# A change to a kernel

A Trainium2 kernel in raw Bass. Each change is traced through the code before it is run; then its result is given, and at the end why.

## The inputs

The reference program's inputs, by name, type and shape:

~~~text
L0_attn_x: float32 [1, 2048, 256]
L0_ffn_Wg: float32 [8, 256]
L0_ffn_W1: float32 [896, 256]
L0_ffn_W2: float32 [256, 896]
L0_ffn_W3: float32 [896, 256]
L0_ffn_A1: float32 [8, 32, 256]
L0_ffn_B1: float32 [8, 896, 32]
L0_ffn_A2: float32 [8, 32, 896]
L0_ffn_B2: float32 [8, 256, 32]
L0_ffn_A3: float32 [8, 32, 256]
L0_ffn_B3: float32 [8, 896, 32]
L1_attn_w_qkv: float32 [768, 256]
L1_attn_w_o: float32 [256, 256]
L1_ffn_gate_weight: float32 [32, 256]
L1_ffn_gate_up_proj: float32 [32, 192, 256]
L1_ffn_down_proj: float32 [32, 256, 96]
~~~

## The kernel

This version passes the check below. Parts that the changes do not touch are left out, as marked.

~~~python
from contextlib import ExitStack
import concourse.bass as bass
import concourse.bacc as bacc
from concourse import mybir
import numpy as np
F32, F32R, BF16, U32 = mybir.dt.float32, mybir.dt.float32r, mybir.dt.bfloat16, mybir.dt.uint32
ALU = mybir.AluOpType
ACT = mybir.ActivationFunctionType
AX_X = mybir.AxisListType.X
P = 128
T, H = 2048, 256
NT = T // P
NB, BLK = 4, 512
TPB = BLK // P
NC = H // P
F, FT = 896, 896 // P
E0, R0 = 8, 32
# ... lines 18 to 29 left out
PARTS = ((1, 0), (0, 1), (0, 0))
class Signal:
    def __init__(self, sem, events, by=1):
        self.sem, self.by = sem, by
        self.at = {e: n + 1 for n, e in enumerate(events)}
    def after(self, event):
        return self.sem, self.by * self.at[event]
# ... lines 37 to 43 left out
def build(nc, x_tm, x_fm, w13_d, a13_d, b13_d, w2a2_d, b2_d, wg0_d, wqkv_d, wo_d, wg1_d, wgu_d, wdn_d,
          ident_d, identb_d, trimax_d, triexp_d, iota_d, out_d):
    with ExitStack() as ctx:
        def sem(name):
            return ctx.enter_context(nc.semaphore(name))
        def sig(name, events, by=1):
            return Signal(sem(name), list(events), by)
        base = (nc.sbuf_base + 31) // 32 * 32
        cursor = [base]
        def at(name, shape, dt, offset=None):
            size = int(np.prod(shape[1:])) * (2 if dt == BF16 else 4)
            if offset is None:
                offset = cursor[0]
            cursor[0] = (offset + size + 31) // 32 * 32
            return nc.alloc_sbuf_tensor_at(name, list(shape), dt, offset=offset)
        x = at("x", [P, NT, H], F32)
        ident = at("ident", [P, P], F32)
        identb = at("identb", [P, P], BF16)
# ... lines 62 to 69 left out
        R = cursor[0]
        xtb = at("xtb", [P, 2, NC, BLK], F32R, R)
        w13 = at("w13", [P, 2, NC, 2, F], F32R)
        a13 = at("a13", [P, 2, NC, 2, E0 * R0], F32R)
        b13 = at("b13", [P, 2, NC, 2, F], F32R)
        w2a2 = at("w2a2", [P, 2, FT, 2 * H], F32R)
        b2 = at("b2", [P, 2, NC, H], F32R)
        wg0 = at("wg0", [P, NC, E0], F32)
        MA = cursor[0]
        ma = at("ma", [P, 2, 2, 2, NC, BLK], F32R)
        silu0 = at("silu0", [P, 2, BLK], F32)
# ... lines 81 to 94 stand in the diff
        rw0 = at("rw0", [P, 2, TPB], F32)
        x2 = at("x2", [P, 2, 2, 3, BLK], F32R)
        B_END = cursor[0]
        g_part = at("g_part", [P, 2, NC, BLK], F32R, MA)
        xt_in = at("xt_in", [P, NC, T], F32, MA)
        att = at("att", [P, NC, H], F32)
        attn = at("attn", [P, NC, H], F32)
        att_t = at("att_t", [P, NC, H], F32)
        nmax_a = at("nmax_a", [P, NC], F32)
        sum_a = at("sum_a", [P, NC], F32)
        rec_a = at("rec_a", [P, NC], F32)
        w13_raw = at("w13_raw", [P, NC, 2, F], F32)
        a13_raw = at("a13_raw", [P, NC, 2, E0 * R0], F32)
        b13_raw = at("b13_raw", [P, NC, 2, F], F32)
        w2a2_raw = at("w2a2_raw", [P, FT, 2 * H], F32)
# ... lines 110 to 117 left out
        probs = at("probs", [P, 4, 2, BLK], F32)
        PR = cursor[0] - 4 * 2 * BLK * 4
        usum = at("usum", [P, BLK], F32)
# ... lines 121 to 163 left out
        ps = nc.alloc_psum_tensor("ps", [P, 8, 512], F32)
# ... lines 165 to 168 left out
        w0_in = {n: sem(f"w0_in_{n}") for n in ("w13", "a13", "b13", "w2a2", "b2")}
# ... lines 170 to 190 left out
        turned_hi = sig("turned_hi", turns)
        turned_lo = sig("turned_lo", turns)
        bb = range(NB)
# ... lines 194 to 208 stand in the diff
        jks = [(b, j, k) for b in bb for j in range(FT) for k in range(3)]
        x2_full = sig("x2_full", jks)
        x2_hi = sig("x2_hi", jks)
        x2_lo = sig("x2_lo", jks)
        down0 = sig("down0", [(b, j) for b in bb for j in range(FT)])
        bc2 = [(b, c) for b in bb for c in range(NC)]
        g_full = sig("g_full", bc2)
        g_hi = sig("g_hi", bc2)
        g_lo = sig("g_lo", bc2)
        out0 = sig("out0", bb)
        bt = [(b, t) for b in bb for t in range(TPB)]
        out0_read = sig("out0_read", bt)
# ... lines 221 to 223 left out
        bm = [(b, m) for b in bb for m in range(4)]
# ... lines 225 to 234 left out
        first_in = [sem(f"first_in{b}") for b in bb]
        stack_in = [sem(f"stack_in{i}") for i in range(2)]
        max_in = [sem(f"max_in{b}") for b in bb]
# ... lines 238 to 282 left out
        logits1 = sig("logits1", bb)
        lg1_shift = sig("lg1_shift", range(2))
        prob_exp = sig("prob_exp", range(2))
        ce_wide = sig("ce_wide", bb)
        ce_ps = sig("ce_ps", bb)
        ce_sb = sig("ce_sb", bb)
# ... lines 289 to 299 left out
        h_lo = sig("h_lo", hjt)
        down1 = sig("down1", hj)
        acc_read = sig("acc_read", [(hf, t) for hf in range(2) for t in range(8)])
# ... lines 303 to 309 stand in the diff
        def tail_turn(r):
            n = r - last_round
            return n // 5 if n >= 0 and n % 5 == 0 and n // 5 < NB - 1 else None
# ... lines 313 to 319 left out
        def _(sp_):
            for b in range(NB):
                sp_.dma_start(x[:, TPB * b:TPB * (b + 1), :], x_tm[:, TPB * b:TPB * (b + 1), :]).then_inc(x_in[b], 16)
            sp_.dma_start(ident[:, :], ident_d).then_inc(consts_in, 16)
            sp_.dma_start(identb[:, :], identb_d).then_inc(consts_in, 16)
# ... lines 325 to 328 left out
            for n, raw, src in (("w13", w13_raw, w13_d), ("a13", a13_raw, a13_d), ("b13", b13_raw, b13_d), ("w2a2", w2a2_raw, w2a2_d),
                                ("b2", b2_raw, b2_d)):
                sp_.dma_start(raw.ap(), src).then_inc(w0_in[n], 16)
            sp_.dma_start(wg0[:, :, :], wg0_d).then_inc(lora_in, 16)
            sp_.wait_ge(*out0_read.after((NB - 1, TPB - 1)))
# ... lines 334 to 381 left out
        def _(pool):
            steps_done = [0]
            def settle(ins):
                steps_done[0] += 1
                ins.then_inc(pool_step, 1)
                pool.wait_ge(pool_step, steps_done[0])
            pool.memset(half_neg[:, :], -0.5).then_inc(pool_const, 1)
            pool.wait_ge(pool_const, 1)
            def rstd(st, b):
                pool.wait_ge(*var_ready.after((st, b)))
                pool.tensor_tensor(ln_rstd[:, b % 2, :], ln_var[:, b % 2, :], half_neg[:, :], ALU.pow) \
                    .then_inc(rstd_ready.sem, 1)
            def max_rows(g, qb):
                n = round_no[g, qb]
                pool.wait_ge(*max_lo.after((g, qb)))
                for h in range(GH):
                    for part in range(2):
                        row = MROW + part
                        pool.dma_start(stack[row:row + 1, g % 2, 0, h, BLK * qb:BLK * (qb + 1)].bitcast(F32)
                                       .rearrange("a (t q) -> a t q", q=P),
                                       mrow[TPB * h:TPB * (h + 1), n % 2, part, :].bitcast(F32)) \
                            .then_inc(max_in[qb], 16)
# ... lines 404 to 410 stand in the diff
                pool.memset(row_fill[:, i, :].bitcast(F32), float(i)).then_inc(fill_ready, 1)
            for i in range(2):
                if i:
# ... lines 414 to 423 left out
            for b in range(NB):
                rstd("C", b)
            for hf in range(2):
                for j in range(JT):
                    n = hj_no(hf, j)
                    pool.wait_ge(*wd_hi.after((hf, j)))
                    settle(pool.tensor_tensor(gu[:, n % 3, 1, :, :, :].rearrange("p a b c -> p (a b c)"),
# ... lines 431 to 433 left out
                    pool.tensor_tensor(dn[:, n % 3, 1, :], dn_raw[:, n % 3, :], dn[:, n % 3, 0, :].bitcast(F32),
                                       ALU.subtract).then_inc(wd_lo.sem, 1)
                    if hf and j == 3:
                        for b in range(2):
                            rstd("D", b)
            for b in range(2, NB):
                rstd("D", b)
        @block.scalar
        def _(act):
            def copy(out, in_):
                return act.activation(out, in_, ACT.Copy)
# ... lines 445 to 448 left out
            def turn_hi(st, b, dst):
                for c in range(NC):
                    act.wait_ge(*turned.after((st, b, c)))
                    copy(dst[:, 0, c, :] if st == "B" else dst[:, 0, c, BLK * b:BLK * (b + 1)], ps[:, turn_bank(st, b, c), :]) \
                        .then_inc(turned_hi.sem, 1)
            for n, raw, part in (("w13", w13_raw, w13), ("a13", a13_raw, a13), ("b13", b13_raw, b13), ("w2a2", w2a2_raw, w2a2),
                                 ("b2", b2_raw, b2)):
                act.wait_ge(w0_in[n], 16)
                copy(part[:, 0], raw.ap()).then_inc(w0_hi.sem, 1)
# ... lines 458 to 471 stand in the diff
                act.activation(exp0[:, :], gap0[:, :], ACT.Exp).then_inc(gap_exp.sem, 1)
                widen(b, ("mask0", "mask1"))
                if b:
# ... lines 475 to 484 stand in the diff
                    elif b:
                        act.wait_ge(*down0.after((b - 1, FT - 1)))
                    for k in range(2):
                        act.wait_ge(*mlp_ps.after((b, j, k)))
# ... lines 489 to 498 stand in the diff
            act.wait_ge(wqkv_in, 16)
            copy(wqkv[:, 0, :, :], wqkv_raw[:, :, :]).then_inc(wqkv_hi, 1)
            for b in range(NB):
                turn_hi("C", b, xtc)
                for m in range(4):
                    n = 4 * b + m
# ... lines 505 to 507 left out
                    copy(qk_out[:, n % 2, 0, :], ps[:, m, :]).then_inc(qk_hi.sem, 1)
                for t in range(TPB * b, TPB * (b + 1)):
                    act.wait_ge(*v_ps.after(t))
                    act.wait_ge(v_ones, 1)
                    copy(vaug[:, 0:NT * HEADS * VW].rearrange("p (t h d) -> p t h d", t=NT, d=VW)[:, t, :, 0:HD],
                         ps[:, 4 + t % 2, 0:H].rearrange("p (h d) -> p h d", d=HD)).then_inc(v_ready.sem, 1)
            for s, (g, qb, kt) in enumerate(real):
                off = max(0, kt - TPB * qb) * P
                for p in range(2):
# ... lines 517 to 519 left out
                    act.activation(probs[:, (2 * s + p) % 4, :, off:BLK], ps[:, 2 * p:2 * p + 2, off:BLK], ACT.Exp,
                                   scale=float(HD) ** -0.5).then_inc(exp_done.sem, 1)
                if (g, qb, kt) == (NG - 1, NB - 2, 0):
                    act.wait_ge(wo_in, 16)
                    copy(wo[:, 0, :, :], wo_raw[:, :, :]).then_inc(wo_hi, 1)
                    act.wait_ge(wg1_in, 16)
                    copy(wg1[:, 0, :, :], wg1_raw[:, :, :]).then_inc(wg1_hi, 1)
# ... lines 527 to 529 left out
            def weights_hi(hf, j):
# ... lines 531 to 536 left out
                copy(dn[:, n % 3, 0, :], dn_raw[:, n % 3, :]).then_inc(wd_hi.sem, 1)
            def wide_weights(hf):
                for b in range(2 * hf, 2 * hf + 2):
                    act.wait_ge(*ce_ps.after(b))
                    copy(ce_bc[:, BLK * b:BLK * (b + 1)], ps[:, b % 2, :]).then_inc(ce_sb.sem, 1)
# ... lines 542 to 550 left out
            for i, (hf, j, tb) in enumerate(hjt):
# ... lines 552 to 561 left out
                copy(hpart[:, n % 2, tb, 0, :], hfull[:, tb, :]).then_inc(h_hi.sem, 1)
# ... lines 563 to 565 left out
        def _(dve):
            done = [0]
            def step(ins):
                done[0] += 1
                ins.then_inc(dve_step, 1)
            def settle():
                dve.wait_ge(dve_step, done[0])
            def low(out, full, hi):
                return dve.tensor_tensor(out, full, hi.bitcast(F32), ALU.subtract)
            def layer_norm(st, b, n_prior=None):
# ... lines 576 to 583 left out
                dve.tensor_scalar(ln_var[:, q, :], ln_mv[:, q, :, 1], EPS, None, ALU.add).then_inc(var_ready.sem, 1)
# ... lines 585 to 605 left out
            for b in range(NB):
                for t in range(TPB * b, TPB * (b + 1)):
                    dve.wait_ge(*mix_ready.after(t))
                    dve.tensor_tensor(x[:, t, :], ps[:, 4 + t % 4, 0:H], x[:, t, :], ALU.add).then_inc(mix_read.sem, 1)
                dve.wait_ge(*mix_read.after(TPB * (b + 1) - 1))
                layer_norm("A", b)
                if b == 0:
                    for n, raw, part in (("w13", w13_raw, w13), ("a13", a13_raw, a13), ("b13", b13_raw, b13), ("w2a2", w2a2_raw, w2a2),
                                         ("b2", b2_raw, b2)):
                        dve.wait_ge(*w0_hi.after(n))
                        low(part[:, 1], raw.ap(), part[:, 0]).then_inc(w0_ready.sem, 1)
            def turn_lo(st, b, dst):
                for c in range(NC):
                    dve.wait_ge(*turned_hi.after((st, b, c)))
                    if st == "B":
                        out, hi = dst[:, 1, c, :], dst[:, 0, c, :]
                    else:
                        out, hi = (dst[:, i, c, BLK * b:BLK * (b + 1)] for i in (1, 0))
                    low(out, ps[:, turn_bank(st, b, c), :], hi).then_inc(turned_lo.sem, 1)
            def masks(b):
                dve.wait_ge(*logits0.after(b))
                step(dve.tensor_copy(lg0[:, :, :].rearrange("p t e -> p (t e)"), ps[:, 0, 0:TPB * E0]))
                settle()
                for t in range(TPB):
                    step(dve.max(top0[:, t, :], lg0[:, t, :]))
                settle()
                for t in range(TPB):
                    step(dve.max_index(idx0[:, t, :], top0[:, t, :], lg0[:, t, :]))
                dve.tensor_tensor(gap0[:, :], top0[:, :, 1], top0[:, :, 0], ALU.subtract).then_inc(gap_ready.sem, 1)
                settle()
                step(dve.tensor_copy(idx0f[:, :, :], idx0[:, :, 0:2]))
                settle()
                for k in range(2):
                    step(dve.tensor_tensor(mask0[:, k, :, :], iota[:, None, 0:E0].broadcast_to([P, TPB, E0]),
                                           idx0f[:, :, k:k + 1].broadcast_to([P, TPB, E0]), ALU.is_equal))
                settle()
                step(dve.tensor_tensor(mdiff[:, :, :], mask0[:, 1, :, :], mask0[:, 0, :, :], ALU.subtract))
# ... lines 643 to 650 stand in the diff
                step(dve.tensor_scalar(den0[:, :], exp0[:, :], 1.0, None, ALU.add))
                settle()
                step(dve.reciprocal(rw0[:, 0, :], den0[:, :]))
                settle()
# ... lines 655 to 677 stand in the diff
                    dve.tensor_tensor(x2f[:, c, :], x2u[:, 0, :], x2u[:, 1, :], ALU.add).then_inc(g_full.sem, 1)
                    dve.wait_ge(*g_full.after((b, c)))
                for c in range(NC):
                    dve.wait_ge(*g_hi.after((b, c)))
                    low(g_part[:, 1, c, :], x2f[:, c, :], g_part[:, 0, c, :]).then_inc(g_lo.sem, 1)
            def residual(b):
                dve.wait_ge(*out0.after(b))
                for t in range(TPB):
                    xt = x[:, TPB * b + t, :]
                    dve.tensor_tensor(xt, ps[:, 6 + t // 2, H * (t % 2):H * (t % 2 + 1)], xt, ALU.add) \
                        .then_inc(out0_read.sem, 1)
            turn_lo("B", 0, xtb)
            for b in range(NB):
                masks(b)
# ... lines 692 to 716 stand in the diff
                        dve.wait_ge(*silu_ready.after((b, j, k)))
# ... lines 718 to 724 stand in the diff
                            dve.wait_ge(*x2_hi.after((b, j, 0)))
                            low(x2[:, slot, 1, 0, :], x2f[:, 0, :], x2[:, slot, 0, 0, :]).then_inc(x2_lo.sem, 1)
# ... lines 727 to 734 stand in the diff
                    dve.wait_ge(*x2_hi.after((b, j, 1)))
# ... lines 736 to 749 stand in the diff
            layer_norm("B", NB - 1)
            dve.wait_ge(*ln_ready.after(("B", NB - 1)))
            dve.memset(vaug[:, :], 1.0).then_inc(v_ones, 1)
            dve.wait_ge(wqkv_hi, 1)
            low(wqkv[:, 1, :, :], wqkv_raw[:, :, :], wqkv[:, 0, :, :]).then_inc(wqkv_ready, 1)
            for b in range(NB):
                turn_lo("C", b, xtc)
                for m in range(4):
                    n = 4 * b + m
                    dve.wait_ge(*qk_hi.after((b, m)))
                    low(qk_out[:, n % 2, 1, :], ps[:, m, :], qk_out[:, n % 2, 0, :]).then_inc(qk_lo.sem, 1)
            def turned_max(g, qb):
# ... lines 762 to 768 left out
                low(mrow[:, n % 2, 1, :], ps[0:GH * TPB, 7, 0:P], mrow[:, n % 2, 0, :]).then_inc(max_lo.sem, 1)
# ... lines 770 to 778 left out
            def attention_residual(t):
                dve.wait_ge(*proj_ps.after(t))
                dve.tensor_tensor(x[:, t, :], ps[:, proj_bank(t), 0:H], x[:, t, :], ALU.add).then_inc(proj_read.sem, 1)
# ... lines 782 to 784 left out
            for s in range(n_steps):
# ... lines 786 to 813 left out
                if 0 <= r < len(real):
                    if real[r] == (NG - 1, NB - 2, 0):
                        dve.wait_ge(wo_hi, 1)
                        low(wo[:, 1, :, :], wo_raw[:, :, :], wo[:, 0, :, :]).then_inc(wo_ready, 1)
                        dve.wait_ge(wg1_hi, 1)
                        low(wg1[:, 1, :, :], wg1_raw[:, :, :], wg1[:, 0, :, :]).then_inc(wg1_ready, 1)
# ... lines 820 to 937 left out
        def _(pe):
            def product(out, pairs, first=True, last=True, **more):
                n, todo = 0, len(pairs) * len(PARTS)
                for lhs, rhs in pairs:
                    for i, k in PARTS:
                        n += 1
                        mm = pe.matmul(out, lhs(i), rhs(k), start=first and n == 1, stop=last and n == todo, **more)
                return mm
            def turn(st, b, src):
                for c in range(NC):
                    for t in range(TPB):
                        mm = pe.transpose(ps[:, turn_bank(st, b, c), P * t:P * (t + 1)], src[:, TPB * b + t, P * c:P * (c + 1)],
                                          ident[:, :])
                    mm.then_inc(turned.sem, 1)
            for t in range(NT):
                if t % TPB == 0:
                    pe.wait_ge(x_in[t // TPB], 16)
                for c in range(NC):
                    mm = pe.matmul(ps[:, c, 0:H], x[:, t, P * c:P * (c + 1)], x[:, t, :], start=t == 0, stop=t == NT - 1)
                    if t == NT - 1:
                        mm.then_inc(energy_ready.sem, 1)
            pe.wait_ge(consts_in, 80)
            for j in range(NC):
                for c in range(NC):
                    if j == 0:
                        pe.wait_ge(*att_norm.after(c))
                    mm = pe.transpose(ps[:, 2 + j, P * c:P * (c + 1)], attn[:, c, P * j:P * (j + 1)], ident[:, :])
                mm.then_inc(att_tps.sem, 1)
            pe.wait_ge(xfm_in, 16)
            pe.wait_ge(*att_tsb.after(NC - 1))
            for t in range(NT):
                if t >= 4:
                    pe.wait_ge(*mix_read.after(t - 4))
                for j in range(NC):
                    mm = pe.matmul(ps[:, 4 + t % 4, 0:H], xt_in[:, j, P * t:P * (t + 1)], att_t[:, j, :],
                                   start=j == 0, stop=j == NC - 1)
                mm.then_inc(mix_ready.sem, 1)
            pe.wait_ge(lora_in, 16)
            def logits(b):
                for c in range(NC):
                    pe.wait_ge(*turned_lo.after(("B", b, c)))
                for t in range(TPB):
                    n = 0
                    for c in range(NC):
                        for i in (1, 0):
                            mm = pe.matmul(ps[:, 0, E0 * t:E0 * (t + 1)],
                                           xtb[:, i, c, P * t:P * (t + 1)].bitcast(F32), wg0[:, c, :],
                                           start=n == 0, stop=n == 3)
                            n += 1
                mm.then_inc(logits0.sem, 1)
# ... lines 988 to 996 stand in the diff
                    product(ps[:, w, :],
                            [(lambda i, c=c: w13[:, i, c, w, P * j:P * (j + 1)], lambda k, c=c: xtb[:, k, c, :])
                             for c in range(NC)], True, False, skip_group_check=True)
# ... lines 1000 to 1006 stand in the diff
                                 False, True, skip_group_check=True)
                mm.then_inc(mlp_ps.sem, 1)
# ... lines 1009 to 1017 stand in the diff
                for t in range(TPB):
                    mm = product(ps[:, 6 + t // 2, H * (t % 2):H * (t % 2 + 1)],
                                 [(lambda i: x2[:, slot, i, 2, P * t:P * (t + 1)], lambda q: w2a2[:, q, j, 0:H])],
                                 j == 0 and t % 2 == 0, False, skip_group_check=True)
                mm.then_inc(down0.sem, 1)
            def lora_out(b):
                for c in range(NC):
                    pe.wait_ge(*g_lo.after((b, c)))
                for t in range(TPB):
                    mm = product(ps[:, 6 + t // 2, H * (t % 2):H * (t % 2 + 1)],
                                 [(lambda i, c=c: g_part[:, i, c, P * t:P * (t + 1)], lambda q, c=c: b2[:, q, c, :])
                                  for c in range(NC)], False, True, skip_group_check=True)
                mm.then_inc(out0.sem, 1)
            pe.wait_ge(*ln_ready.after(("A", 0)))
            turn("B", 0, x)
            logits(0)
            for b in range(NB):
                widen(b, ("mask0", "mask1"))
                pe.wait_ge(*wide_sb.after((b, "mask1")))
                if b == 0:
                    pe.wait_ge(*w0_ready.after("w13"))
# ... lines 1039 to 1045 stand in the diff
                    pe.wait_ge(*w0_ready.after("a13"))
                for w in range(2):
                    for c in range(NC):
# ... lines 1049 to 1055 stand in the diff
                        pe.wait_ge(*x2_full.after((b, j - 1, 1)))
# ... lines 1057 to 1086 stand in the diff
                pe.wait_ge(*ln_ready.after(("B", b)))
                if b:
                    for c in range(NC):
# ... lines 1090 to 1092 left out
                for m in range(4):
                    if b:
                        pe.wait_ge(*qk_lo.after((b - 1, m)))
                    product(ps[:, m, :],
                            [(lambda i, c=c: wqkv[:, i, c, P * m:P * (m + 1)],
                              lambda k, c=c: xtc[:, k, c, BLK * b:BLK * (b + 1)]) for c in range(NC)]) \
                        .then_inc(qk_ps.sem, 1)
                for t in range(TPB * b, TPB * (b + 1)):
                    if t >= 2:
                        pe.wait_ge(*v_ready.after(t - 2))
                    product(ps[:, 4 + t % 2, 0:H],
# ... lines 1104 to 1108 left out
            def score_units(s, first, last):
                for u in units_at[s][first:last] if s < len(units_at) else []:
# ... lines 1111 to 1121 left out
                    mm = pe.matmul(ps[:, 4 + n % 2, 0:width], stack[:, g % 2, 0, h, P * qt:P * (qt + 1)],
                                   stack[:, g % 2, 1, h, BLK * kb:BLK * kb + width], start=True, stop=not last)
                    if last:
                        mm = pe.matmul(ps[:, 4 + n % 2, width - P:width], identb[:, :], trimax[:, :],
                                       start=False, stop=True)
                    mm.then_inc(scored.sem, 1)
            def values(r):
# ... lines 1129 to 1134 left out
                for h in range(GH):
                    v0 = (kt * HEADS + GH * g + h) * VW
                    mm = pe.matmul(ps[32 * h:32 * (h + 1), 6, off:BLK], vaug[:, v0:v0 + 32],
                                   probs[:, (2 * r + h // 2) % 4, h % 2, off:BLK],
                                   start=kt == 0, stop=kt == TPB * (qb + 1) - 1, skip_group_check=True)
                mm.then_inc(pv_done.sem, 1)
# ... lines 1141 to 1155 left out
            for s in range(n_steps):
# ... lines 1157 to 1163 left out
                for p in range(2):
                    score_units(s, p, p + 1)
                    if 0 <= r < len(real):
                        if r:
                            pe.wait_ge(*exp_done.after((r - 1, p)))
                        for h in (2 * p, 2 * p + 1):
                            mm = pe.matmul(ps[:, h, off:BLK], stack[:, g % 2, 1, h, P * kt:P * (kt + 1)],
                                           stack[:, g % 2, 0, h, BLK * qb + off:BLK * (qb + 1)],
                                           start=True, stop=not diag)
                            if diag:
                                mm = pe.matmul(ps[:, h, off:off + P], identb[:, :], triexp[:, :],
                                               start=False, stop=True)
                        mm.then_inc(st_ready.sem, 1)
# ... lines 1177 to 1180 left out
                if s in max_at:
# ... lines 1182 to 1184 left out
                    pe.transpose(ps[0:GH * TPB, 7, 0:P], nmx[:, n % 2, :], ident[:, :]).then_inc(max_turned.sem, 1)
                if s in out_at:
                    pe.wait_ge(*u_copied.after(out_at[s]))
                    misc_free(pe, ("out", out_at[s]))
                    for t in range(TPB):
                        mm = pe.transpose(ps[:, 7, P * t:P * (t + 1)], usum[:, P * t:P * (t + 1)], ident[:, :])
                    mm.then_inc(u_turned.sem, 1)
# ... lines 1192 to 1206 left out
            def logits1_of(b):
                pe.wait_ge(*turned_lo.after(("D", b, NC - 1)))
                for t in range(TPB * b, TPB * (b + 1)):
                    at_ = E1 * (t % PAIR)
                    mm = product(ps[:, 7 - b // 2, at_:at_ + E1],
                                 [(lambda i, c=c: xtd[:, i, c, P * t:P * (t + 1)], lambda k, c=c: wg1[:, k, c, :])
                                  for c in range(NC)])
                mm.then_inc(logits1.sem, 1)
# ... lines 1215 to 1226 left out
            def widen_weights(hf):
                for b in range(2 * hf, 2 * hf + 2):
                    pe.wait_ge(*ce_wide.after(b))
                    for t in range(TPB):
                        mm = pe.transpose(ps[:, b % 2, P * t:P * (t + 1)], cex[:, b % 2, t, :], ident[:, :])
                    mm.then_inc(ce_ps.sem, 1)
            def down(hf, j):
# ... lines 1234 to 1238 left out
                for a in range(PAIR):
                    tb, t = a // 4, a % 4
                    mm = product(ps[:, a // 2, H * (a % 2):H * (a % 2 + 1)],
                                 [(lambda i: hpart[:, n % 2, tb, i, P * t:P * (t + 1)], lambda k: dn[:, n % 3, k, :])],
                                 j == 0 and a % 2 == 0, j == JT - 1, skip_group_check=True)
                mm.then_inc(down1.sem, 1)
            pe.wait_ge(*turned_lo.after(("D", NB - 1, NC - 1)))
            pe.wait_ge(*lg1_shift.after(1))
            for hf in range(2):
                for j in range(JT):
                    n = hj_no(hf, j)
                    pe.wait_ge(*wd_lo.after((hf, j)))
                    for tb in range(2):
# ... lines 1252 to 1254 left out
                        for w in range(2):
                            mm = product(ps[:, 4 + 2 * tb + w, :],
                                         [(lambda i, c=c: gu[:, n % 3, i, c, w, :],
                                           lambda k, c=c: xtd[:, k, c, col:col + BLK]) for c in range(NC)])
                        mm.then_inc(gu_ps.sem, 1)
# ... lines 1260 to 1266 left out
def kernel(**inputs):
# ... lines 1268 to 1276 left out
    B = [a["L0_ffn_B1"], a["L0_ffn_B3"]]
# ... lines 1278 to 1306 left out
~~~

## The check

Each version is built for the chip and then run in the instruction-level simulator with its race detector on. The run must end, and the outputs must be finite and agree with the reference within bounds. A version can fail by a data race, a semaphore race, a deadlock, NaN or inf, wrong values, a read of memory that it has not written, or a refusal by the build. The simulator fills memory that was never written with NaN and refuses most reads of bytes that still belong to an earlier tile.

## Change 1, to the kernel above

~~~diff
--- before.py
+++ after.py
@@ -81,14 +81,15 @@
         x2f = at("x2f", [P, 2, BLK], F32)
         x2u = at("x2u", [P, 2, BLK], F32)
         bc = at("bc", [P, 4, BLK], F32)
-        mx = at("mx", [P, 4, TPB, P], F32)
+        bc_mask = at("bc_mask", [P, 2, BLK], BF16)
+        mx = at("mx", [P, 2, TPB, P], F32)
+        mx_mask = at("mx_mask", [P, 2, TPB, P], BF16)
         lg0 = at("lg0", [P, TPB, E0], F32)
         top0 = at("top0", [P, TPB, 8], F32)
         idx0 = at("idx0", [P, TPB, 8], U32)
         idx0f = at("idx0f", [P, TPB, 2], F32)
         mask0 = at("mask0", [P, 2, TPB, E0], F32)
         mdiff = at("mdiff", [P, TPB, E0], F32)
-        mw0 = at("mw0", [P, 2, TPB, E0], F32)
         gap0 = at("gap0", [P, TPB], F32)
         exp0 = at("exp0", [P, TPB], F32)
         den0 = at("den0", [P, TPB], F32)
@@ -194,15 +195,17 @@
         logits0 = sig("logits0", bb)
         gap_ready = sig("gap_ready", bb)
         gap_exp = sig("gap_exp", bb)
-        wides = [(b, i) for b in bb for i in ("mask0", "mask1", "rw0", "rw1", "mw0", "mw1")]
+        wides = [(b, i) for b in bb for i in ("mask0", "mask1", "rw0", "rw1")]
         wide = sig("wide", wides)
         wide_ps = sig("wide_ps", wides)
         wide_sb = sig("wide_sb", wides)
         a_ps = sig("a_ps", [(b, w, c) for b in bb for w in range(2) for c in range(NC)])
-        bkwc = [(b, k, w, c) for b in bb for k in range(2) for w in range(2) for c in range(NC)]
-        ma_full = sig("ma_full", bkwc)
-        ma_hi = sig("ma_hi", bkwc)
-        ma_lo = sig("ma_lo", bkwc)
+        bwc = [(b, w, c) for b in bb for w in range(2) for c in range(NC)]
+        ma_full = sig("ma_full", [i + (k,) for i in bwc for k in range(2)])
+        ma_hi = sig("ma_hi", [i + (k,) for i in bwc for k in range(2)])
+        ma_lo = [sig(f"ma_lo{k}", bwc) for k in range(2)]
+        mw_ready = sig("mw_ready", bb)
+        rows2_done = sig("rows2_done", bb)
         jk = [(b, j, k) for b in bb for j in range(FT) for k in range(2)]
         mlp_ps = sig("mlp_ps", jk)
         silu_ready = sig("silu_ready", jk)
@@ -303,7 +306,8 @@
         stored = sem("stored")
         def hj_no(hf, j):
             return hf * JT + j
-        wide_place = {"mask0": (0, 0), "mask1": (1, 1), "rw0": (2, 2), "rw1": (3, 3), "mw0": (0, 4), "mw1": (1, 5)}
+        wide_place = {"mask0": (mx_mask[:, 0], identb, 0, bc_mask[:, 0, :]), "mask1": (mx_mask[:, 1], identb, 1, bc_mask[:, 1, :]),
+                      "rw0": (mx[:, 0], ident, 2, bc[:, 2, :]), "rw1": (mx[:, 1], ident, 3, bc[:, 3, :])}
         def turn_bank(st, b, c):
             return {"B": 0, "C": 6, "O": 4, "D": 2 + 2 * (b % 2)}[st] + c
         last_round = real.index((NG - 1, NB - 1, 0))
@@ -404,7 +408,20 @@
             for b in range(NB):
                 rstd("A", b)
             for b in range(NB):
-                rstd("B", b)
+                for i, (w, c) in enumerate([(w, c) for w in range(2) for c in range(NC)]):
+                    pool.wait_ge(*ma_hi.after((b, w, c, 1)))
+                    pool.tensor_tensor(ma[:, 1, w, 1, c, :], x2u[:, i % 2, :], ma[:, 0, w, 1, c, :].bitcast(F32),
+                                       ALU.subtract).then_inc(ma_lo[1].sem, 1)
+                pool.wait_ge(*wide_sb.after((b, "rw1")))
+                pool.wait_ge(*ma_lo[1].after((b, 1, NC - 1)))
+                if b:
+                    pool.wait_ge(*g_full.after((b - 1, NC - 1)))
+                settle(pool.tensor_tensor(bc[:, 0, :], bc_mask[:, 0, :], bc[:, 2, :], ALU.mult))
+                settle(pool.tensor_tensor(bc[:, 1, :], bc_mask[:, 0, :], bc_mask[:, 1, :], ALU.add))
+                pool.tensor_tensor(bc[:, 1, :], bc[:, 1, :], bc[:, 3, :], ALU.mult).then_inc(mw_ready.sem, 1)
+                if b:
+                    rstd("B", b - 1)
+            rstd("B", NB - 1)
             pool.wait_ge(*out0_read.after((NB - 1, TPB - 1)))
             pool.wait_ge(*rstd_ready.after(("B", NB - 1)))
             for i in range(2):
@@ -458,14 +475,12 @@
             def widen(b, names):
                 for i in names:
                     act.wait_ge(*wide_ps.after((b, i)))
-                    slot, bank = wide_place[i]
+                    _, _, bank, place = wide_place[i]
                     if b and i in ("rw0", "rw1"):
                         act.wait_ge(*x2_full.after((b - 1, FT - 1, 2)))
-                    elif b and i in ("mask0", "mask1"):
-                        act.wait_ge(*g_full.after((b - 1, NC - 1)))
-                    elif i in ("mw0", "mw1"):
-                        act.wait_ge(*ma_full.after((b, 1, 1, NC - 1)))
-                    copy(bc[:, slot, :], ps[:, bank, :]).then_inc(wide_sb.sem, 1)
+                    elif b:
+                        act.wait_ge(*mw_ready.after(b - 1))
+                    copy(place, ps[:, bank, :]).then_inc(wide_sb.sem, 1)
             turn_hi("B", 0, xtb)
             for b in range(NB):
                 act.wait_ge(*gap_ready.after(b))
@@ -475,10 +490,10 @@
                     for c in range(NC):
                         act.wait_ge(*g_full.after((b - 1, c)))
                         copy(g_part[:, 0, c, :], x2f[:, c, :]).then_inc(g_hi.sem, 1)
-                for i, (k, w, c) in enumerate([(k, w, c) for k in range(2) for w in range(2) for c in range(NC)]):
-                    act.wait_ge(*ma_full.after((b, k, w, c)))
-                    copy(ma[:, 0, w, k, c, :], x2f[:, i % 2, :]).then_inc(ma_hi.sem, 1)
-                widen(b, ("rw0", "rw1", "mw0", "mw1"))
+                for i, (w, c) in enumerate([(w, c) for w in range(2) for c in range(NC)]):
+                    for k, full in enumerate((x2f, x2u)):
+                        act.wait_ge(*ma_full.after((b, w, c, k)))
+                        copy(ma[:, 0, w, k, c, :], full[:, i % 2, :]).then_inc(ma_hi.sem, 1)
                 for j in range(FT):
                     if j >= 2:
                         act.wait_ge(*down0.after((b, j - 2)))
@@ -489,10 +504,12 @@
                         act.activation(silu0[:, k, :], ps[:, 0, :], ACT.Silu).then_inc(silu_ready.sem, 1)
                         act.wait_ge(*x2_full.after((b, j, k)))
                         copy(x2[:, (b * FT + j) % 2, 0, k, :], x2f[:, k, :]).then_inc(x2_hi.sem, 1)
+                        if (j, k) == (0, 0):
+                            widen(b, ("rw0", "rw1"))
+                    if j == FT - 1 and b < NB - 1:
+                        turn_hi("B", b + 1, xtb)
                     act.wait_ge(*x2_full.after((b, j, 2)))
                     copy(x2[:, (b * FT + j) % 2, 0, 2, :], x2u[:, 0, :]).then_inc(x2_hi.sem, 1)
-                if b < NB - 1:
-                    turn_hi("B", b + 1, xtb)
             for c in range(NC):
                 act.wait_ge(*g_full.after((NB - 1, c)))
                 copy(g_part[:, 0, c, :], x2f[:, c, :]).then_inc(g_hi.sem, 1)
@@ -643,8 +660,8 @@
                 settle()
                 for k, src in ((0, mask0[:, 0, :, :]), (1, mdiff[:, :, :])):
                     if b:
-                        dve.wait_ge(*wide_ps.after((b - 1, f"mw{k}")))
-                    dve.tensor_copy(mx[:, k, :, :].rearrange("p t (r e) -> p t r e", e=E0),
+                        dve.wait_ge(*wide_ps.after((b - 1, f"mask{k}")))
+                    dve.tensor_copy(mx_mask[:, k, :, :].rearrange("p t (r e) -> p t r e", e=E0),
                                     src[:, :, None, :].broadcast_to([P, TPB, P // E0, E0])).then_inc(wide.sem, 1)
             def weights(b):
                 dve.wait_ge(*gap_exp.after(b))
@@ -655,23 +672,16 @@
                 step(dve.tensor_tensor(rw0[:, 1, :], exp0[:, :], rw0[:, 0, :], ALU.mult))
                 settle()
                 for k in range(2):
-                    step(dve.tensor_tensor(mw0[:, k, :, :], mask0[:, k, :, :],
-                                           rw0[:, k, :, None].broadcast_to([P, TPB, E0]), ALU.mult))
-                settle()
-                for k in range(2):
                     if b:
                         dve.wait_ge(*wide_ps.after((b - 1, f"rw{k}")))
-                    dve.tensor_copy(mx[:, 2 + k, :, :], rw0[:, k, :, None].broadcast_to([P, TPB, P])) \
+                    dve.tensor_copy(mx[:, k, :, :], rw0[:, k, :, None].broadcast_to([P, TPB, P])) \
                         .then_inc(wide.sem, 1)
-                for k in range(2):
-                    dve.wait_ge(*wide_ps.after((b, f"mask{k}")))
-                    dve.tensor_copy(mx[:, k, :, :].rearrange("p t (r e) -> p t r e", e=E0),
-                                    mw0[:, k, :, None, :].broadcast_to([P, TPB, P // E0, E0])).then_inc(wide.sem, 1)
             def lora_sum(b):
-                dve.wait_ge(*down0.after((b, FT - 1)))
+                dve.wait_ge(*rows2_done.after(b))
+                dve.wait_ge(*mw_ready.after(b))
+                dve.wait_ge(*x2_hi.after((b, FT - 1, 2)))
                 for c in range(NC):
                     for k in range(2):
-                        dve.wait_ge(*wide_sb.after((b, f"mw{k}")))
                         step(dve.tensor_tensor(x2u[:, k, :], ps[:, 2 + 2 * k + c, :], bc[:, k, :], ALU.mult))
                     settle()
                     dve.wait_ge(*x2_hi.after((b, FT - 1, c)))
@@ -692,25 +702,18 @@
                 if b:
                     lora_sum(b - 1)
                 weights(b)
-                if b:
-                    residual(b - 1)
-                todo = [(k, w, c) for k in range(2) for w in range(2) for c in range(NC)]
-                def ma_low(i):
-                    k, w, c = todo[i]
-                    dve.wait_ge(*ma_hi.after((b, k, w, c)))
-                    low(ma[:, 1, w, k, c, :], x2f[:, i % 2, :], ma[:, 0, w, k, c, :]).then_inc(ma_lo.sem, 1)
-                for i, (k, w, c) in enumerate(todo):
-                    dve.wait_ge(*wide_sb.after((b, f"mask{k}")))
+                for i, (w, c) in enumerate([(w, c) for w in range(2) for c in range(NC)]):
                     dve.wait_ge(*a_ps.after((b, w, c)))
-                    if i >= 2:
-                        ma_low(i - 2)
-                        dve.wait_ge(*ma_lo.after((b,) + todo[i - 2]))
-                    elif b:
-                        dve.wait_ge(*g_lo.after((b - 1, NC - 1)))
-                    dve.tensor_tensor(x2f[:, i % 2, :], ps[:, 2 + 2 * w + c, :], bc[:, k, :], ALU.mult) \
-                        .then_inc(ma_full.sem, 1)
-                ma_low(6)
-                ma_low(7)
+                    for k, full in enumerate((x2f, x2u)):
+                        dve.wait_ge(*wide_sb.after((b, f"mask{k}")))
+                        if i >= 2 and k:
+                            dve.wait_ge(*ma_lo[1].after((b, (i - 2) // NC, (i - 2) % NC)))
+                        elif b and i < 2:
+                            dve.wait_ge(*g_lo.after((b - 1, NC - 1)))
+                        dve.tensor_tensor(full[:, i % 2, :], ps[:, 2 + 2 * w + c, :], bc_mask[:, k, :], ALU.mult) \
+                            .then_inc(ma_full.sem, 1)
+                    dve.wait_ge(*ma_hi.after((b, w, c, 0)))
+                    low(ma[:, 1, w, 0, c, :], x2f[:, i % 2, :], ma[:, 0, w, 0, c, :]).then_inc(ma_lo[0].sem, 1)
                 for j in range(FT):
                     slot = (b * FT + j) % 2
                     for k in range(2):
@@ -718,7 +721,7 @@
                         if j:
                             dve.wait_ge(*x2_lo.after((b, j - 1, k)))
                         else:
-                            dve.wait_ge(*ma_lo.after((b, 1, 1, NC - 1)))
+                            dve.wait_ge(*ma_lo[0].after((b, 1, NC - 1)))
                         dve.tensor_tensor(x2f[:, k, :], ps[:, 1, :], silu0[:, k, :], ALU.mult) \
                             .then_inc(x2_full.sem, 1)
                         if k == 0:
@@ -727,8 +730,8 @@
                     dve.wait_ge(*x2_full.after((b, j, 1)))
                     if j:
                         dve.wait_ge(*x2_lo.after((b, j - 1, 2)))
-                    elif b:
-                        dve.wait_ge(*g_full.after((b - 1, NC - 1)))
+                    else:
+                        dve.wait_ge(*ma_lo[1].after((b, 1, NC - 1)))
                     for k in range(2):
                         dve.wait_ge(*wide_sb.after((b, f"rw{k}")))
                         step(dve.tensor_tensor(x2u[:, k, :], x2f[:, k, :], bc[:, 2 + k, :], ALU.mult))
@@ -736,14 +739,16 @@
                     low(x2[:, slot, 1, 1, :], x2f[:, 1, :], x2[:, slot, 0, 1, :]).then_inc(x2_lo.sem, 1)
                     settle()
                     dve.tensor_tensor(x2u[:, 0, :], x2u[:, 0, :], x2u[:, 1, :], ALU.add).then_inc(x2_full.sem, 1)
+                    if j == FT - 1 and b < NB - 1:
+                        turn_lo("B", b + 1, xtb)
                     dve.wait_ge(*x2_hi.after((b, j, 2)))
                     low(x2[:, slot, 1, 2, :], x2u[:, 0, :], x2[:, slot, 0, 2, :]).then_inc(x2_lo.sem, 1)
+                    if j == 0 and b:
+                        residual(b - 1)
                     if j == 1 and b:
                         dve.wait_ge(*out0_read.after((b - 1, TPB - 1)))
                         layer_norm("B", b - 1)
                 dve.wait_ge(*x2_lo.after((b, FT - 1, 2)))
-                if b < NB - 1:
-                    turn_lo("B", b + 1, xtb)
             lora_sum(NB - 1)
             residual(NB - 1)
             dve.wait_ge(*out0_read.after((NB - 1, TPB - 1)))
@@ -988,9 +993,9 @@
             def widen(b, names):
                 for i in names:
                     pe.wait_ge(*wide.after((b, i)))
-                    slot, bank = wide_place[i]
+                    src, unit, bank, _ = wide_place[i]
                     for t in range(TPB):
-                        mm = pe.transpose(ps[:, bank, P * t:P * (t + 1)], mx[:, slot, t, :], ident[:, :])
+                        mm = pe.matmul(ps[:, bank, P * t:P * (t + 1)], src[:, t, :], unit[:, :], start=True, stop=True)
                     mm.then_inc(wide_ps.sem, 1)
             def hidden(j):
                 for w in range(2):
@@ -1000,7 +1005,7 @@
             def lora(b, j, k):
                 for w in range(2):
                     if j == 0:
-                        pe.wait_ge(*ma_lo.after((b, k, w, NC - 1)))
+                        pe.wait_ge(*ma_lo[k].after((b, w, NC - 1)))
                     mm = product(ps[:, w, :],
                                  [(lambda i, c=c: b13[:, i, c, w, P * j:P * (j + 1)],
                                    lambda q, c=c: ma[:, q, w, k, c, :]) for c in range(NC)],
@@ -1009,9 +1014,10 @@
             def down_lora(b, j, k, c):
                 slot = (b * FT + j) % 2
                 pe.wait_ge(*x2_lo.after((b, j, k)))
-                product(ps[:, 2 + 2 * k + c, :],
+                mm = product(ps[:, 2 + 2 * k + c, :],
                         [(lambda i: w2a2[:, i, j, H + P * c:H + P * (c + 1)], lambda q: x2[:, slot, q, k, :])],
                         j == 0, j == FT - 1, skip_group_check=True)
+                return mm
             def down_sum(b, j):
                 slot = (b * FT + j) % 2
                 pe.wait_ge(*x2_lo.after((b, j, 2)))
@@ -1039,7 +1045,6 @@
                 hidden(0)
                 if b:
                     pe.wait_ge(*g_full.after((b - 1, NC - 1)))
-                    lora_out(b - 1)
                 else:
                     pe.wait_ge(*mix_read.after(NT - 1))
                 if b == 0:
@@ -1049,7 +1054,9 @@
                         product(ps[:, 2 + 2 * w + c, :],
                                 [(lambda q, i=i: a13[:, q, i, w, P * c:P * (c + 1)], lambda q, i=i: xtb[:, q, i, :])
                                  for i in range(NC)]).then_inc(a_ps.sem, 1)
-                if b == 0:
+                if b:
+                    lora_out(b - 1)
+                else:
                     pe.wait_ge(*w0_ready.after("b2"))
                 for j in range(FT):
                     if j:
@@ -1057,30 +1064,32 @@
                         hidden(j)
                     lora(b, j, 0)
                     if j == 0:
-                        pe.wait_ge(*ma_full.after((b, 1, 1, NC - 1)))
-                        widen(b, ("rw0", "rw1", "mw0", "mw1"))
-                        if b:
-                            pe.wait_ge(*out0_read.after((b - 1, TPB - 1)))
+                        pe.wait_ge(*ma_full.after((b, 1, NC - 1, 1)))
+                        widen(b, ("rw0", "rw1"))
                     else:
                         if j == 1:
-                            pe.wait_ge(*wide_sb.after((b, "mw1")))
+                            pe.wait_ge(*wide_sb.after((b, "rw1")))
                         for k, c in ((0, 0), (0, 1), (1, 0)):
                             down_lora(b, j - 1, k, c)
                     pe.wait_ge(*x2_full.after((b, j, 0)))
                     lora(b, j, 1)
                     if j:
                         down_lora(b, j - 1, 1, 1)
+                        if j == 1 and b:
+                            pe.wait_ge(*out0_read.after((b - 1, TPB - 1)))
                         down_sum(b, j - 1)
                 pe.wait_ge(*x2_full.after((b, FT - 1, 1)))
                 if b < NB - 1:
                     pe.wait_ge(*ln_ready.after(("A", b + 1)))
                     turn("B", b + 1, x)
-                for k in range(2):
-                    for c in range(NC):
-                        down_lora(b, FT - 1, k, c)
-                down_sum(b, FT - 1)
+                for c in range(NC):
+                    down_lora(b, FT - 1, 0, c)
                 if b < NB - 1:
                     logits(b + 1)
+                for c in range(NC):
+                    mm = down_lora(b, FT - 1, 1, c)
+                mm.then_inc(rows2_done.sem, 1)
+                down_sum(b, FT - 1)
             lora_out(NB - 1)
             pe.wait_ge(wqkv_ready, 1)
             for b in range(NB):
~~~

### Trace

1. The diff, in order.
 - Allocation: `bc_mask` (BF16) and `mx_mask` (BF16) are new, `mx` has 2 slots instead of 4, `mw0` goes. `g_part` is untouched.
 - Signals: `wides` loses mw0/mw1; `ma_full`/`ma_hi` run (b, w, c, k); `ma_lo` becomes two signals; `mw_ready` and `rows2_done` are new.
 - `wide_place`: masks use banks 0 and 1, rw uses banks 2 and 3.
 - Pool: makes the k=1 low parts of `ma`, then `bc[:, 0]` and `bc[:, 1]`, and `rstd("B", b - 1)` moves.
 - Scalar: `widen` waits change, the `ma` copies alternate `x2f`/`x2u`, `widen(rw)` sits after (j, k) = (0, 0), and `turn_hi` moves earlier.
 - Vector: masks go to `mx_mask`, `lora_sum` has new waits, the `ma` loop is rewritten, and `residual` and `turn_lo` move.
 - Tensor: `widen` is a plain matmul, `lora_out(b - 1)` moves behind the `a13` products, the `out0_read` wait moves to j == 1, and the tail is reordered around `logits`.

2. Space. Bytes per partition: `bc_mask` 2·512·2 = +2048; `mx` 8192 to 4096 = -4096; `mx_mask` 2·4·128·2 = +2048; `mw0` 2·4·8·4 = -256. The net is -256, so there is no growth.

3. Mask arithmetic. `mx_mask[:, 1]` carries `mdiff` = mask1 - mask0, with values -1, 0, 1, exact in BF16. A matmul computes lhsT.T @ rhs, so `src[:, t, :]` against a unit matrix is the transpose, into fp32 PSUM. Pool forms mask0·rw0 and (mask0 + mdiff)·rw1 = mask1·rw1, the two former mw values. Both operands of each matmul share a dtype. Pool's operands are all in SBUF, as it needs.

4. Counters. Vector increments `wide` as mask0, mask1, rw0, rw1 per b; `wide_ps` and `wide_sb` follow the same order on Tensor and Scalar. `ma_full` increments k inside (w, c), and Scalar's copies use the same nesting. `ma_lo[1]` is Pool's alone, `ma_lo[0]` Vector's alone. Each count matches its event list.

5. Does `x2u` survive until Pool has read it? At i=2, k=1, Vector waits `ma_lo[1].after((b, 0, 0))`; at i=3, (b, 0, 1). At j=0 the `else` waits `ma_lo[1].after((b, 1, NC - 1))` before writing `x2u`. Those three waits cover all four uses.

6. Does `x2f[:, 0]` at i=2, k=0 overwrite data under `low` of i=0? No direct wait on `ma_lo[0]` stands there. Vector has passed `ma_hi.after((b, 0, 1, 0))`, which follows `ma_full` of i=1, an instruction behind that `low` on Vector's strict FIFO queue. Scalar's read for i=0 was waited for through `ma_hi.after((b, 0, 0, 0))`. This write-after-read rests on a chain around a later instruction of one FIFO engine, a weaker guard than before but not an evident fault.

7. `bc[:, 0:2]` and `bc_mask`. Pool writes `bc` after `g_full.after((b - 1, NC - 1))`, so the last `lora_sum` has read it. `lora_sum(b)` waits `mw_ready.after(b)`. Scalar overwrites `bc_mask` in b+1 after `mw_ready.after(b)`, and Pool's last `bc_mask` read was settled before that increment. Vector's reads of it precede `ma_lo[1]`, which Pool awaited.

8. Tail of a block. `turn` writes banks 0 and 1 after `x2_full.after((b, FT - 1, 1))`. Scalar reaches `turn_hi` before waiting for `x2_full` (b, 6, 2), and Vector increments that before its own `turn_lo`, so `logits(b + 1)` gets its `turned_lo` and no cycle forms. `lora_sum(b)` reads banks 2 to 5 after `rows2_done`, which stands behind all the (j=6) row products; `down_sum` goes on in banks 6 and 7 only.

9. The moved `residual`. It runs at the end of j=0 and waits `out0`, which Tensor issues before its j loop. Tensor's `out0_read` wait stands before `down_sum(b, 0)` at j=1, the first new write to banks 6 and 7. That order is closed.

10. The moved `lora_out(b - 1)`. What bytes does it read? It uses `g_part[:, i, c, ...]`, and the allocation is `g_part = at("g_part", [P, 2, NC, BLK], F32R, MA)`. `MA = cursor[0]` is taken right before `ma = at("ma", [P, 2, 2, 2, NC, BLK], F32R)`. With a base that is a multiple of 32, both start at MA. `g_part` covers 2·2·512·4 = 8192 bytes. In `ma`, one (i, w) block is 2·2·512·4 = 8192 bytes, so `g_part` is exactly `ma[:, 0, 0, :, :, :]`: `g_part[:, 0, c]` is `ma[:, 0, 0, 0, c]`, and `g_part[:, 1, c]` is `ma[:, 0, 0, 1, c]`.

11. Who writes those bytes in block b=1? Scalar first copies `g_part[:, 0, c]` after `g_full` of block 0. It then runs `copy(ma[:, 0, w, k, c, :], full[:, i % 2, :])` for (w, c, k) = (0, 0, 0), having waited only for `ma_full.after((1, 0, 0, 0))`. Vector issues that product after `a_ps.after((1, 0, 0))`, `wide_sb` for mask0 and `g_lo.after((0, NC - 1))`. None of these includes `out0`.

12. Tensor's order in b=1 before the change: `lora_out(0)`, then the `a13` products with `a_ps`. Matmuls complete in program order, so `a_ps` implied that `g_part` had been read. Afterwards the order is `a_ps` (0,0), (0,1), (1,0), (1,1), and only then `lora_out(0)`. The first `a_ps` releases Vector, then Scalar's write of `ma[:, 0, 0, 0, 0, :]`, while Tensor still has three products of six matmuls each and then the 48 matmuls of `lora_out(0)` to do.

13. Does another wait close it? `lora_out` waits `g_lo` only, which orders the fill of `g_part` before its read. Between `g_full` and the `ma` copies Scalar waits on nothing of `out0` or `out0_read`. Vector's `residual(0)`, formerly ahead of the `ma` loop and itself waiting for `out0`, now comes after it at j=0. Both former guards, Tensor's order and the `residual` wait, are gone. Scalar's write and Tensor's read of the same 2048 bytes are unordered, and likewise for the other three (k, c) of w=0.

14. Block 0 has no `lora_out`, so it runs clean; blocks 1, 2 and 3 all have the conflict. Wrong correction terms would also follow where Scalar gets there first, but the unordered pair itself is met first by a race detector.

15. Forecast: counters, space, operand types and progress hold up. The weaker chain of step 6 is only a doubt. The certain fault is the alias of `g_part` and `ma[:, 0, 0]` across Scalar and Tensor in block 1, to be reported as a data race in SBUF.

Verdict before the run: it fails with a data race (chance of passing: 4 in 100).

### Result

The version failed with a data race.

~~~text
RaceCondition: Single-core race (core 0)
WRITE(ma_67) without proper synchronization with prior op READ(g_part_86) which is PE instruction #621, but this WRITE is only synchronized with PE instructions through #602.
Prior Instruction I-7633 :  PE Matmult wait:S[g_lo]>=2 out=[dt.float32@ps_set+3072:[[4096, 128], [1, 256]]] in=[dt.float32r@b2_65_set:[[1024, 128], [1, 256]], dt.float32r@g_part_86_set+1024:[[2048, 128], [1, 128]]] start_tensor_calc=False stop_tensor_calc=False tile_size=(128, 128) tile_position=(0, 0) 
Current Instruction I-1036 : ACT Activation wait:S[ma_full]>=10 out=[dt.float32r@ma_67_set+1024:[[8192, 128], [1, 512]]] in=[dt.float32@x2u_70_set:[[1024, 128], [1, 512]], 0, 1, 0] func=ActivationFunctionType.Copy  update:S[ma_hi]++1
~~~

## Trying a fix

Steps 10 to 13 found it: PE #621 is `lora_out`'s `g_part` read at +1024 (`g_part[:, 0, 1]`), and the write is Scalar's copy after `ma_full` 10, `ma[:, 0, 0, 1, 0]` at the same +1024. Scalar must await `out0`; that keeps `lora_out` behind the `a13` products.

~~~diff
--- before.py
+++ after.py
@@ -491,4 +491,6 @@
                         act.wait_ge(*g_full.after((b - 1, c)))
                         copy(g_part[:, 0, c, :], x2f[:, c, :]).then_inc(g_hi.sem, 1)
+                if b:
+                    act.wait_ge(*out0.after(b - 1))
                 for i, (w, c) in enumerate([(w, c) for w in range(2) for c in range(NC)]):
                     for k, full in enumerate((x2f, x2u)):
~~~

`out0` is incremented by the last matmul of `lora_out(b - 1)`, so every read of `g_part` precedes Scalar's first `ma` copy. Vector and Pool write only `ma[:, 1]` here, outside the alias. No cycle forms: Scalar has already issued `g_hi`, Vector's `g_lo` needs nothing later, and neither the `a13` products nor `lora_out` awaits an `ma` copy. Counts and space stay. The remaining risk is a second fault hidden in the reordered tail or in left-out lines. Chance of passing: 86 in 100.

The patched version passed the check.

The pass confirms that the wait on `out0` orders `lora_out(b - 1)` before the `ma` copies, though the version was not run on a chip. It is a cure; the copies lose their overlap with `lora_out`, while the `a13` products stay in front. A separate buffer for `g_part` would also remove the alias, if the space allows (not run). "`g_part[:, 0, 1]`" is wrong: offsets count elements, `NC * BLK` is 1024, so it is `g_part[:, 1, 0]`.

## Why change 1 failed

The rule is from the Trainium skill's architecture page: the engines run independently and synchronise only through semaphores, so unsynced access to the same memory is a hazard. Before the change Tensor's program order and Vector's `residual` ahead of the `ma` loop protected these bytes. A chip could be harmed: Scalar can destroy correction terms before Tensor reads them (not run).

The trace in hindsight. The forecast was right. Steps 10 to 13 decided it and hold where they name the alias at `MA`, the swapped Tensor order and both lost guards.

Step 12 is false in "the 48 matmuls of `lora_out(0)`": `TPB` 4 times two pairs times three `PARTS` is 24. Its "three products of six matmuls each" is right and fits the gap from #602 to #621, if #602 is the first `a_ps` matmul (likely).

Steps 11 and 12 follow the (0, 0, 0) write; the message names (0, 0, 1), which step 13 includes among "the other three". The indirect ordering doubted in step 6 stands unchanged in the patched version, so the simulator accepts it. No deciding step rested on left-out lines.

To carry over. When a consumer is moved later on its engine, or a block holding a wait is moved, look up every buffer it reads for an overlapping allocation, and check that the alias's next writer is still ordered after that read has completed, by its own wait or through a chain of waits and engine order.
